# A change to a kernel

A Trainium2 kernel in Tile for eight cores. Each change is traced through the code before it is run; then its result is given, and at the end why.

## The inputs

From the reference program:

~~~python
kernel_name = 'mk_sandwich_d1_jaxref_r8_494994'
~~~

The reference program's inputs, by name, type and shape, before any split over the cores:

~~~text
L0_attn_x: bfloat16 [4, 1024, 128]
L0_attn_w_down_q: bfloat16 [64, 128]
L0_attn_w_down_kv: bfloat16 [64, 128]
L0_attn_w_up_q: bfloat16 [1024, 64]
L0_attn_w_up_k: bfloat16 [1024, 64]
L0_attn_w_up_v: bfloat16 [1024, 64]
L0_attn_w_out: bfloat16 [128, 1024]
L0_attn_ln_scale: bfloat16 [128]
L0_attn_ln_bias: bfloat16 [128]
L0_ffn_router_kernel_DE: bfloat16 [128, 8]
L0_ffn_kernel_gating_EDF: bfloat16 [8, 128, 256]
L0_ffn_kernel_up_EDF: bfloat16 [8, 128, 256]
L0_ffn_kernel_down_EFD: bfloat16 [8, 256, 128]
~~~

## The kernel

This version passes the check below. Parts that the changes do not touch are left out, as marked.

~~~python
import numpy as np
from concourse import bass, mybir
dt = mybir.dt
F16, BF, F32 = dt.float16, dt.bfloat16, dt.float32
ACT = mybir.ActivationFunctionType
ALU = mybir.AluOpType
PSUM = bass.MemoryType.PSUM
EPS = 1e-5
# ... lines 9 to 15 stand in the diff
    inv = 1.0 / 10000.0 ** (np.arange(0, 64, 2, dtype=np.float32) / 64)
    fr = np.outer(np.arange(1024, dtype=np.float32), inv)
    cos = np.concatenate([np.cos(fr), np.cos(fr)], -1)[:, ::2].T
    sin = np.concatenate([np.sin(fr), np.sin(fr)], -1)[:, ::2].T
    C = np.concatenate([cos, cos, cos, cos], 0)
    S = np.concatenate([-sin, sin, -sin, sin], 0)
    tab = np.stack([C, S], 1)
    rope = np.zeros((2, 128, 2, 1024), np.float32)
    for half in range(2):
        for t in range(4):
            own = half * 512 + 4 * np.arange(128) + t
            par = (1 - half) * 512 + 4 * np.arange(128) + t
            rope[half, :, :, OWN_POS[t] * 128 : OWN_POS[t] * 128 + 128] = tab[:, :, own]
# ... lines 29 to 38 left out
def kernel(tc, ins, outs):
# ... lines 40 to 45 left out
    x_d = ins[pre + "x"]
    import contextlib
    st = contextlib.ExitStack()
    with st:
        cp = st.enter_context(tc.tile_pool(name="const", bufs=1))
        wp = st.enter_context(tc.tile_pool(name="work", bufs=4))
        pS = st.enter_context(tc.tile_pool(name="pS", bufs=2, space=PSUM))
# ... lines 53 to 60 stand in the diff
        every_t = [cp.tile([128, 8, n * 128], BF, name=f"every{t}") for t, n in STORES]
        okm = cp.tile([1, 8], F32, name="okm")
        oks = cp.tile([1, 8, 8], F32, name="oks")
        every = [every_t[0][:], every_t[1][:], every_t[2][:, :, 0:128], every_t[2][:, :, 128:256]]
        main = st.enter_context(contextlib.ExitStack())
        cc = main.enter_context(
# ... lines 67 to 73 stand in the diff
        def mm(o, l, r, start=True, stop=True, **kw):
            return nc.tensor.matmul(o, l, r, start=start, stop=stop, **kw)
        def bank(tag="m", dtype=F32):
            if tag == "m":
                return pM.tile([128, 512 if dtype == F32 else 1024], dtype, name="bm", tag="m")
            return {"Y": Y, "pt": Y[:, 256:512].bitcast(F16), "ptb": Y[:, 256:512].bitcast(BF), "ao": Y[:, 128:256], "py": Y[:, 0:128]}[tag]
        Y = pY.tile([128, 512], F32, name="Y")
        held = set()
        def lock(name):
            while name in held:
                yield "hop"
            held.add(name)
# ... lines 86 to 88 left out
        ph = nc.gpsimd.snap(1 - (ppid & 1))
        pr = nc.s_assert_within(ppid >> 1, 0, 3)
        x_sb = cp.tile([128, 8, 128], BF, name="x_sb")
        cst = cp.tile([128, 384], F16, name="cst")
        rope = cp.tile([128, 2, 1024], F16, name="rope")
        xo = x_d[0, bass.ds(half * 512, 512), :].rearrange("(p t) d -> p t d", t=4)
        xp = x_d[0, bass.ds((1 - half) * 512, 512), :].rearrange("(p t) d -> p t d", t=4)
        nc.sync.dma_start(out=x_sb[:, 0:2, :], in_=xo[:, 0:2, :])
        nc.sync.dma_start(out=x_sb[:, 2:4, :], in_=xp[:, 0:2, :])
        epsh = cp.tile([128, 1], F32, name="epsh")
        nc.vector.memset(epsh[:], float(EPS * EPS / (1.0 + EPS)))
# ... lines 100 to 106 left out
        nc.gpsimd.dma_start(out=sbr[:, 0, :], in_=ins[pre + "ln_scale"][:].unsqueeze(0))
        nc.gpsimd.dma_start(out=sbr[:, 1, :], in_=ins[pre + "ln_bias"][:].unsqueeze(0))
        wqk = cp.tile([128, 4, 128], BF, name="wqk")
        nc.sync.dma_start(out=wqk[:, :, 0:64], in_=ins[pre + "w_up_q"][bass.ds(half * 512, 512), :].rearrange("(t p) c -> p t c", p=128))
        nc.sync.dma_start(out=wqk[:, :, 64:128], in_=ins[pre + "w_up_k"][bass.ds(half * 512, 512), :].rearrange("(t p) c -> p t c", p=128))
        nc.sync.dma_start(out=x_sb[:, 4:6, :], in_=xp[:, 2:4, :])
        nc.sync.dma_start(out=x_sb[:, 6:8, :], in_=xo[:, 2:4, :])
        for a in range(2):
            nc.sync.dma_start(
                out=rope[:, :, 512 * a : 512 * a + 512],
                in_=rope_d[bass.ds(half, 1), :, :, 512 * a : 512 * a + 512].rearrange("o p a b -> p (o a) b"),
# ... lines 118 to 120 left out
        cka = cp.tile([128, 8, 65], F16, name="cka")
        ident = cst[:, 0:128]
        perm = cst[:, 128:384]
        identb = cp.tile([128, 128], BF, name="identb")
        nhalf = cp.tile([128, 4], F32, name="nhalf")
        wv = cp.tile([128, 4, 128], BF, name="wv")
        wT = [cp.tile([128, 4, 256], BF, name=f"wT{s}") for s in range(2)]
        kT = [cp.tile([128, 1024], F16, name=f"kT{j}") for j in range(NJ)]
        qT = [cp.tile([128, 4, 2, 256], F16, name=f"qT{j}") for j in range(NJ)]
# ... lines 130 to 135 stand in the diff
            e.memset(qT[j][64:128, :, 0, :], 0.0)
            e.memset(qT[j][0:64, :, 1, :], 0.0)
        nc.gpsimd.memset(wv[:], 0.0)
        nc.gpsimd.tensor_copy(identb[:], ident)
        wdT = cp.tile([128, 128], F16, name="wdT")
        sbf = cp.tile([128, 2], F32, name="sbf")
        bet = cp.tile([128, 1], F32, name="bet")
# ... lines 143 to 145 left out
        def down_weight():
            ps = wps["d"] = bank("m")
            mm(ps[:, 0:128], wdn[:], ident)
            for k in range(2):
                mm(ps[:, 384 + k : 385 + k], sbr[:, k, :], one[:])
            nc.scalar.copy(wdTu[:], ps[:, 0:128])
            nc.vector.tensor_copy(sbf[:], ps[:, 384:386])
            nc.vector.tensor_scalar(wdT[:], ps[:, 0:128], sbf[:, 0:1], float((1.0 + EPS) ** -0.5), ALU.mult, ALU.mult)
            nc.vector.tensor_copy(sb2[:], ps[:, 384:386])
        def down_bias():
            mm(wps["d"][:, 256:257], wdTu[:], sb2[:, 1:2])
        def up_mm(j2):
            ps = wps[j2] = bank("m")
            for k in range(2):
                mm(ps[:, k * 256 : k * 256 + 256], wqk[:, 2 * j2 + k, :], perm)
        def up_copy(j2, s):
            r = slice(64 * s, 64 * s + 64)
            nc.scalar.copy(wT[s][r, 2 * j2 : 2 * j2 + 2, :].rearrange("p a b -> p (a b)"), wps[j2][r, :])
        bsx = cp.tile([128, 8, 6], F32, name="bsx")
        mvx = cp.tile([128, 8, 2], F32, name="mvx")
        rh = cp.tile([128, 8], F32, name="rh")
        ry = cp.tile([128, 8], F32, name="ry")
        xn = cp.tile([128, 8, 128], F16, name="xn")
        xnT = cp.tile([128, 1024], F16, name="xnT")
        cT = cp.tile([128, 1024], F16, name="cT")
        def g_stats(g):
            for i in range(4 * g, 4 * g + 4):
                nc.vector.bn_stats(bsx[:, i, :], x_sb[:, i, :])
            for i in range(4 * g, 4 * g + 4):
                nc.vector.bn_aggr(mvx[:, i, :], bsx[:, i, :])
            s = slice(4 * g, 4 * g + 4)
            nc.scalar.activation(rh[:, s], mvx[:, s, 1], ACT.Sqrt, bias=epsh[:, 0:1])
            nc.vector.reciprocal(rh[:, s], rh[:, s])
        def g_norm(g):
            for i in range(4 * g, 4 * g + 4):
                nc.vector.tensor_scalar(xn[:, i, :], x_sb[:, i, :], mvx[:, i, 0:1], rh[:, i : i + 1], ALU.subtract, ALU.mult)
        def g_trans(g):
            pt = bank("pt")
            for i in range(4 * g, 4 * g + 4):
                nc.tensor.transpose(pt[:, (i % 4) * 128 : (i % 4) * 128 + 128], xn[:, i, :], ident)
            nc.scalar.copy(xnT[:, 512 * g : 512 * g + 512], pt)
# ... lines 187 to 191 left out
        def g_cka(g):
            pt = bank("pt")
# ... lines 194 to 217 left out
        for si, (q0, C) in enumerate(SEGS):
# ... lines 219 to 222 left out
        Sb, Pb, Ob, Onb = {}, {}, {}, {}
        def QK(i):
            if i >= len(blocks):
                return
            si, q0, C, j, b, nb = blocks[i]
            S = Sb[i] = pS.tile([128, 1024], F32, name="S")
# ... lines 229 to 236 left out
        def PV(i):
            si, q0, C, j, b, nb = blocks[i]
# ... lines 239 to 241 left out
                Ob[0] = pO.tile([128, 512], F32, name="O")
            Ov = Ob[0][:, 0 : 2 * nq * 66].rearrange("p (h t c) -> p h t c", h=2, t=nq)
            for kk in range(nk):
                kt = b * nk + kk
                for h in range(2):
                    for t in range(nq):
                        mm(
# ... lines 249 to 255 left out
            if b == nb - 1:
                if j == 0:
                    Onb[si] = wp.tile([128, nq, 512], F16, name="On", bufs=3)
                On = Onb[si]
                t0 = q0 // 128
                rl = rl_all[:, t0 : t0 + nq, 2 * j : 2 * j + 2].rearrange("p t h -> p h t")
                nc.vector.reciprocal(rl, Ov[:, :, :, 64])
                nc.vector.tensor_tensor(
                    On[:, :, j * 128 : j * 128 + 128].rearrange("p t (h c) -> p h t c", h=2),
                    Ov[:, :, :, 0:64],
                    rl.unsqueeze(3).to_broadcast([128, 2, nq, 64]),
                    ALU.mult,
                )
        wo = cp.tile([128, 512], BF, name="wo")
        M = cp.tile([128, 4, 128], F16, name="M")
        wr = cp.tile([128, 8], BF, name="wr")
        wg = cp.tile([128, 8, 256], BF, name="wg")
        wu = cp.tile([128, 8, 256], BF, name="wu")
        wdw = cp.tile([128, 8, 2, 128], BF, name="wdw")
        def late_loads():
            for t in (wo[0:1, 0:1], wr[0:1, 0:1], wg[0:1, 0, 0:1], wu[0:1, 0, 0:1], wdw[0:1, 0, 0, 0:1]):
                nc.vector.tensor_copy(t, cT[0:1, 1023:1024])
            nc.sync.dma_start(out=wo[:], in_=ins[pre + "w_out"][:, bass.ds(half * 512, 512)])
            wv_d = ins[pre + "w_up_v"][bass.ds(half * 512, 512), :].rearrange("(t h p) c -> h p t c", h=2, p=64)
            nc.sync.dma_start(out=wv[0:64, :, 0:64], in_=wv_d[0])
            nc.sync.dma_start(out=wv[64:128, :, 64:128], in_=wv_d[1])
            nc.sync.dma_start(out=wr[:], in_=ins["L0_ffn_router_kernel_DE"][:, :])
            nc.sync.dma_start(out=wg[:], in_=ins["L0_ffn_kernel_gating_EDF"][:, :, :].rearrange("e d f -> d e f"))
            nc.sync.dma_start(out=wu[:], in_=ins["L0_ffn_kernel_up_EDF"][:, :, :].rearrange("e d f -> d e f"))
            nc.sync.dma_start(out=wdw[:], in_=ins["L0_ffn_kernel_down_EFD"][:, :, :].rearrange("e (a p) d -> p e a d", p=128))
        y_sb = cp.tile([128, 4, 128], F32, name="y_sb")
        H = "hop"
        def build_M():
            woT = cp.tile([128, 4, 128], BF, name="woT")
            yield from lock("Y")
            for k in range(4):
                nc.tensor.transpose(bank("ptb")[:, k * 128 : k * 128 + 128], wo[:, k * 128 : k * 128 + 128], identb[:])
            yield H
            nc.vector.tensor_copy(woT[:].rearrange("p a b -> p (a b)"), bank("ptb"))
            yield H
            held.discard("Y")
            ps = bank("m")
# ... lines 298 to 311 stand in the diff
                nc.gpsimd.tensor_scalar(ry[:, t : t + 1], mvx[:, i, 1:2], EPS, None, ALU.add)
            nc.gpsimd.tensor_tensor(ry[:, 0:4], ry[:, 0:4], nhalf[:, 0:4], ALU.pow)
            for t in range(4):
                i = OWN_POS[t]
                nc.gpsimd.tensor_scalar(y_sb[:, t, :], x_sb[:, i, :], mvx[:, i, 0:1], ry[:, t : t + 1], ALU.subtract, ALU.mult)
        def late_units():
            for j in range(NJ):
                yield from lock("Y")
                unit(j, False, 3, tags=("Y",))
                yield H
                held.discard("Y")
        def out_proj(On, t, mid=None):
            yield from lock("Y")
            pt = bank("pt")
            for j in range(NJ):
                nc.tensor.transpose(pt[:, j * 128 : j * 128 + 128], On[:, t, j * 128 : j * 128 + 128], ident)
            yield H
            OnT = wp.tile([128, 4, 128], F16, name="OnT")
            nc.vector.tensor_copy(OnT[:].rearrange("p a b -> p (a b)"), pt[:])
            if mid:
                mid()
            yield H
            ao_ps = bank("ao")
            for j in range(NJ):
# ... lines 336 to 369 stand in the diff
            t, n = STORES[k]
            ov = out[:, :, :].flatten_outer_dims().rearrange("(r p t) d -> p r t d", r=8, p=128)
            nc.sync.dma_start(out=ov[:, :, t : t + n, :], in_=every_t[k][:].rearrange("p r (t d) -> p r t d", t=n))
        def ln_rstd(src, res):
            bs = wp.tile([128, 6], F32, name="bs")
            mv = wp.tile([128, 2], F32, name="mv", bufs=8)
            r = wp.tile([128, 1], F32, name="r", bufs=8)
            nc.vector.bn_stats(bs[:], src)
            yield 200
            nc.vector.bn_aggr(mv[:], bs[:])
            yield 100
            nc.vector.tensor_scalar(r[:], mv[:, 1:2], EPS, None, ALU.add)
            nc.gpsimd.tensor_tensor(r[:], r[:], nhalf[:, 0:1], ALU.pow)
            res[:] = [mv[:, 0:1], r[:]]
            yield H
# ... lines 385 to 391 stand in the diff
            yield from tail_rest(ao, t, mine, lambda: publish(t))
        def tail_rest(ao, t, dest, done):
            st_ = []
            yield from ln_rstd(ao[:], st_)
            held.discard("Y")
            x1 = wp.tile([128, 128], F32, name="x1")
            nc.vector.tensor_scalar(x1[:], ao[:], st_[0], st_[1], ALU.subtract, ALU.mult)
            yield 256
            nc.vector.tensor_add(x1[:], x1[:], x_sb[:, OWN_POS[t], :])
            yield 200
            yield from ln_rstd(x1[:], st_)
            th = wp.tile([128, 128], F16, name="th")
            nc.vector.tensor_scalar(th[:], x1[:], st_[0], st_[1], ALU.subtract, ALU.mult)
            yield H
            yield from lock("Y")
            pt = bank("pt")
            nc.tensor.transpose(pt[:, 0:128], th[:], ident)
            yield H
            tT = wp.tile([128, 128], F16, name="tT")
            nc.vector.tensor_copy(tT[:], pt[:, 0:128])
            yield H
            mm(bank("ao")[:, 0:8], tT[:], wr[:])
            W = wp.tile([128, 8], F32, name="W")
            def router():
                yield H
                lg = wp.tile([128, 8], F32, name="lg")
                nc.vector.tensor_copy(lg[:], bank("ao")[:, 0:8])
                yield 70
                srt = wp.tile([128, 8], F32, name="srt")
                nc.vector.max(srt[:], lg[:])
                yield 70
                nm = wp.tile([128, 1], F32, name="nm")
                nc.vector.tensor_scalar(nm[:], srt[:, 0:1], -1.0, None, ALU.mult)
                yield H
                held.discard("Y")
                ex = wp.tile([128, 8], F32, name="ex")
                sm = wp.tile([128, 1], F32, name="sm")
                nc.scalar.activation(ex[:], srt[:], ACT.Exp, bias=nm[:, 0:1], accum_out=sm[:, 0:1])
                yield H
                d = wp.tile([128, 1], F32, name="d")
                nc.vector.reciprocal(sm[:], sm[:])
                yield 70
                nc.vector.scalar_tensor_tensor(d[:], ex[:, 1:2], -1.0, sm[:], ALU.add, ALU.mult)
                yield H
                tt = wp.tile([128, 1], F32, name="tt")
                nc.scalar.activation(tt[:], d[:], ACT.Tanh, scale=-0.5)
                yield H
                w2 = wp.tile([128, 2], F32, name="w2")
                W2 = wp.tile([128, 8], F32, name="W2")
                nc.vector.tensor_scalar(w2[:, 0:1], tt[:], -0.25, 0.25, ALU.mult, ALU.add)
                nc.vector.tensor_scalar(w2[:, 1:2], tt[:], 0.5, None, ALU.mult)
                yield 140
                nc.vector.tensor_scalar(W2[:], lg[:], srt[:, 1:2], w2[:, 0:1], ALU.is_ge, ALU.mult)
                nc.vector.tensor_scalar(W[:], lg[:], srt[:, 0:1], w2[:, 1:2], ALU.is_equal, ALU.mult)
                yield 140
                nc.vector.tensor_add(W[:], W[:], W2[:])
                yield H
                state["w"] = True
            state = {}
            bg.append(router())
            yield from lock("experts")
            acc = wp.tile([128, 128], F32, name="acc")
            pgu, tg, hh = {}, {}, {}
            for e in range(9):
                if e < 8:
                    p = pgu[e] = bank("m")
                    for f in range(2):
                        mm(p[:, f * 128 : f * 128 + 128], wg[:, e, f * 128 : f * 128 + 128], tT[:])
                    for f in range(2):
                        mm(p[:, 256 + f * 128 : 384 + f * 128], wu[:, e, f * 128 : f * 128 + 128], tT[:])
                    tg[e] = wp.tile([128, 256], F16, name="tg")
                    nc.scalar.activation(tg[e][:], p[:, 0:256], ACT.Tanh, scale=0.5)
                if e >= 1:
                    p, t_ = pgu.pop(e - 1), tg.pop(e - 1)
                    nc.vector.scalar_tensor_tensor(t_[:], t_[:], 1.0, p[:, 0:256], ALU.add, ALU.mult)
                    yield 330
                    hh[e - 1] = wp.tile([128, 256], F16, name="hh", bufs=9)
                    nc.vector.tensor_mul(hh[e - 1][:], t_[:], p[:, 256:512])
                    yield 330
                yield H
            while not state.get("w"):
                yield H
            pys = []
            acc1 = wp.tile([128, 128], F32, name="acc1")
            for a in range(3):
                if a < 2:
                    pys.append(bank("m"))
                    for n in range(4 * a, 4 * a + 4):
                        for f in range(2):
                            mm(pys[a][:, (n % 4) * 128 : (n % 4) * 128 + 128], hh[n][:, f * 128 : f * 128 + 128], wdw[:, n, f, :], start=(f == 0), stop=(f == 1))
                if a > 0:
                    for n in range(4 * a - 4, 4 * a):
                        py = pys[a - 1][:, (n % 4) * 128 : (n % 4) * 128 + 128]
                        ac = (acc, acc1)[n % 2]
                        if n < 2:
                            nc.vector.tensor_scalar(ac[:], py, W[:, n : n + 1], None, ALU.mult)
                        else:
                            nc.vector.scalar_tensor_tensor(ac[:], py, W[:, n : n + 1], ac[:], ALU.mult, ALU.add)
                        yield 263
                if a < 2:
                    yield H
            nc.vector.tensor_add(acc[:], acc[:], acc1[:])
            yield H
            held.discard("experts")
            yield from ln_rstd(acc[:], st_)
            nc.vector.tensor_scalar(acc[:], acc[:], st_[0], st_[1], ALU.subtract, ALU.mult)
# ... lines 498 to 712 stand in the diff
            nc.vector.reduce_sum(bad[:], oks[:].rearrange("p a b -> p (a b)"), axis=mybir.AxisListType.X)
            nc.vector.tensor_scalar(badi[:], bad[:], 65535.5, None, ALU.is_lt)
        def fallback():
            V = nc.vector
            fin = cp.tile([128, 4, 128], BF, name="fin")
            allf = cp.tile([128, 8, 512], BF, name="allf")
            aos = [cp.tile([128, 128], F32, name=f"ao_f{t}") for t in range(4)]
            for t in range(4):
                nc.gpsimd.tensor_copy(aos[t][:], y_sb[:, t, :])
            with tc.For_i(0, 2, 1) as hh:
                if True:
                    r = bass.ds(hh * 512, 512)
# ... lines 725 to 736 left out
                    for j in range(NJ):
# ... lines 738 to 741 left out
                    for t in range(4):
                        c0 = OWN_POS[t] * 128
                        u, o = c0 // 256, c0 % 256
                        On = wp.tile([128, 512], F16, name="Onf", bufs=2)
                        for j in range(NJ):
                            for h in range(2):
                                S = pS.tile([128, 1024], F32, name="S")
                                for c in range(2):
                                    mm(S[:, c * 512 : c * 512 + 512], qT[j][:, u, h, o : o + 128], kT[j][:, c * 512 : c * 512 + 512])
                                mx = wp.tile([128, 1], F32, name="mx")
                                V.reduce_max(mx[:], S[:], axis=mybir.AxisListType.X)
                                V.tensor_scalar(mx[:], mx[:], -0.125, None, ALU.mult)
                                P = wp.tile([128, 1024], BF, name="P")
                                l = wp.tile([128, 1], F32, name="lf")
                                nc.scalar.activation(P[:], S[:], ACT.Exp, bias=mx[:, 0:1], scale=0.125, accum_out=l[:, 0:1])
                                pt = bank("m", BF)
                                for kt in range(8):
                                    nc.tensor.transpose(pt[:, kt * 128 : kt * 128 + 128], P[:, kt * 128 : kt * 128 + 128], identb[:])
                                PT = wp.tile([128, 1024], BF, name="PTf", bufs=2)
                                V.tensor_copy(PT[:], pt[:])
                                O = pO.tile([128, 512], F32, name="O")
                                for kt in range(8):
                                    mm(O[:, 0:64], PT[:, kt * 128 : kt * 128 + 128], cka[:, kt, 0:64], start=(kt == 0), stop=(kt == 7))
                                V.reciprocal(l[:], l[:])
# ... lines 766 to 768 left out
                        V.tensor_add(aos[t][:], bank("ao"), aos[t][:])
# ... lines 770 to 774 left out
            with tc.collective(replica_groups=[list(range(8))], shared_outs=[allf[:]], sems=1) as c2:
                inc = c2.remote_dma_broadcast_einops(allf[:], fin[:].rearrange("p t d -> p (t d)"), remote_sem=c2.sems[0], repeat="R p f -> S p R f")
                c2.wait_inc(c2.sems[0], inc, acquire=[allf[:]])
            ov = out[:, :, :].flatten_outer_dims().rearrange("(r p t) d -> p r (t d)", r=8, p=128)
            nc.gpsimd.dma_start(out=ov, in_=allf[:])
        bg = []
        def run_bg(budget):
            live = list(bg)
            while live and budget > 0:
                for g in list(live):
                    try:
                        c = next(g)
                    except StopIteration:
                        bg.remove(g)
                        live.remove(g)
                        continue
                    if c == H:
                        live.remove(g)
                    else:
                        budget -= c
# ... lines 795 to 823 left out
        nblk = len(blocks)
# ... lines 825 to 827 left out
        for i, (si, q0, C, j, b, nb) in enumerate(blocks):
            if b == 0 and si in first_unit and i > 0:
                todo.append((i, j, False, first_unit[si]))
            if si == 0 and i > 3:
                todo.append((i, j, True, b))
        for i in range(nblk + 1):
            if i < nblk:
# ... lines 835 to 841 left out
            while todo and (todo[0][0] <= i + LOOK and n < 2 or i > 9 and n < 1 and (i < 19 or i % 2 == 0)):
                _, j, isk, u = todo.pop(0)
                unit(j, isk, u, tags=("m", "m", "Y") if i < 13 else ("m",))
# ... lines 845 to 849 left out
                make_xc()
            if i == 12:
                bg.append(build_M())
            run_bg(1000)
            if not closes or i >= 32:
                PV(i - 1)
# ... lines 856 to 866 stand in the diff
            store(k)
        guard_flag()
        any_bad = nc.values_load(badi[0:1, 0:1])
        main.close()
        with tc.If(any_bad, preferred_fallthrough_block=False):
            fallback()
~~~

## The check

Each version is built for the chip and then run in the instruction-level simulator with its race detector on. The run must end, and the outputs must be finite and agree with the reference within bounds. A version can fail by a data race, a semaphore race, a deadlock, NaN or inf, wrong values, a read of memory that it has not written, or a refusal by the build. The simulator fills memory that was never written with NaN and refuses most reads of bytes that still belong to an earlier tile. Tile gives a tile its slot at its first write; tiles of one tag take their slots in the order in which the code first writes them, while other ready work may be reordered; a deadlock over slots is found when the kernel is built.

## Change 1, to the kernel above

~~~diff
--- before.py
+++ after.py
@@ -9,7 +9,7 @@
 NJ = 4
 OWN_POS = [0, 1, 6, 7]
 PAR_POS = [2, 3, 4, 5]
-SEGS = [(256, 256), (0, 128), (128, 128), (512, 256), (768, 256)]
+SEGS = [(256, 256), (0, 128), (128, 128), (512, 128), (768, 128), (640, 128), (896, 128)]
 def input_shard_spec():
     return {"L0_attn_x": (("core_a", "core_b"), None, None)}
 def _tables():
@@ -53,8 +53,8 @@
         pO = st.enter_context(tc.tile_pool(name="pO", bufs=1, space=PSUM))
         pM = st.enter_context(tc.tile_pool(name="pM", bufs=2, space=PSUM))
         pY = st.enter_context(tc.tile_pool(name="pY", bufs=1, space=PSUM))
-        snd = [cp.tile([128, 2, 128], F16, name=f"snd{k}") for k in range(2)]
-        rcv = [cp.tile([128, 8, 256], F16, name=f"rcv{k}") for k in range(2)]
+        snd = [cp.tile([128, n * 128], F16, name=f"snd{k}") for k, n in enumerate((2, 1, 1))]
+        rcv = [cp.tile([128, 8, n * 128], F16, name=f"rcv{k}") for k, n in enumerate((2, 1, 1))]
         mine = cp.tile([128, 4, 128], BF, name="mine")
         PIECES = [(0, 1), (1, 1), (2, 1), (3, 1)]
         STORES = [(0, 1), (1, 1), (2, 2)]
@@ -67,7 +67,7 @@
             tc.collective(
                 replica_groups=[list(range(8))],
                 shared_outs=[r[:] for r in rcv] + [e[:] for e in every_t] + [oks[:]],
-                sems=7,
+                sems=8,
             )
         )
         main.enter_context(tc.manual_schedule())
@@ -130,6 +130,8 @@
         nc.vector.memset(wT[0][64:128], 0.0)
         nc.vector.memset(wT[1][0:64], 0.0)
         nc.gpsimd.memset(nhalf[:], -0.5)
+        ones = cp.tile([128, 1], F16, name="ones")
+        nc.gpsimd.memset(ones[:], 1.0)
         nc.gpsimd.memset(cka[:, :, 64:65], 1.0)
         for j in range(NJ):
             e = nc.vector if j == 0 else nc.gpsimd
@@ -298,14 +300,13 @@
             for k in range(4):
                 mm(ps[:, k * 128 : k * 128 + 128], wv[:, k, :], woT[:, k, :])
             nc.vector.tensor_copy(M[:].rearrange("p a b -> p (a b)"), ps[:])
-        xc = cp.tile([128, 2, 128], F32, name="xc")
-        vx2 = cp.tile([128, 2], F32, name="vx2")
-        x1m = cp.tile([128, 2, 128], F32, name="x1m")
+        xc = cp.tile([128, 128], F32, name="xc")
+        vx2 = cp.tile([128, 1], F32, name="vx2")
+        x1m = cp.tile([128, 128], F32, name="x1m")
         def make_xc():
-            for t in range(2):
-                i = OWN_POS[2 + t]
-                nc.gpsimd.tensor_scalar(xc[:, t, :], x_sb[:, i, :], mvx[:, i, 0:1], None, ALU.subtract)
-            nc.gpsimd.tensor_scalar(vx2[:], mvx[:, 6:8, 1], 1.0 + EPS, None, ALU.add)
+            i = OWN_POS[3]
+            nc.gpsimd.tensor_scalar(xc[:], x_sb[:, i, :], mvx[:, i, 0:1], None, ALU.subtract)
+            nc.gpsimd.tensor_scalar(vx2[:], mvx[:, i, 1:2], 1.0 + EPS, None, ALU.add)
         def make_y():
             for t in range(4):
                 i = OWN_POS[t]
@@ -336,34 +337,37 @@
                 mm(ao_ps[:, 0:128], OnT[:, j, :], M[:, j, :], start=(j == 0), stop=(j == NJ - 1))
             yield H
         def send_partial(On, k):
+            n = (2, 1, 1)[k]
             yield from lock("Y")
             pt = Y[:].bitcast(F16)
-            for t in range(2):
+            for t in range(n):
                 for j in range(NJ):
                     nc.tensor.transpose(pt[:, (4 * t + j) * 128 : (4 * t + j) * 128 + 128], On[:, t, j * 128 : j * 128 + 128], ident)
             yield H
             OnT = wp.tile([128, 8, 128], F16, name="OnT2", bufs=1)
-            nc.vector.tensor_copy(OnT[:].rearrange("p a b -> p (a b)"), pt)
-            yield H
-            yield H
-            for t in range(2):
+            nc.vector.tensor_copy(OnT[:, 0 : 4 * n, :].rearrange("p a b -> p (a b)"), pt[:, 0 : 512 * n])
+            yield H
+            if n > 1:
+                yield H
+            for t in range(n):
                 for j in range(NJ):
                     mm(Y[:, t * 128 : t * 128 + 128], OnT[:, 4 * t + j, :], M[:, j, :], start=(j == 0), stop=(j == NJ - 1))
             yield H
-            nc.vector.tensor_copy(snd[k][:].rearrange("p t d -> p (t d)"), Y[:, 0:256])
+            nc.vector.tensor_copy(snd[k][:], Y[:, 0 : 128 * n])
             yield H
             held.discard("Y")
-            inc = cc.remote_dma_broadcast_einops(rcv[k][:], snd[k][:].rearrange("p t d -> p (t d)"), remote_sem=cc.sems[k], repeat="R p f -> S p R f")
+            inc = cc.remote_dma_broadcast_einops(rcv[k][:], snd[k][:], remote_sem=cc.sems[k], repeat="R p f -> S p R f")
             cc.wait_inc(cc.sems[k], inc, acquire=[rcv[k][:]])
-        def add_partial(yr, t, n):
-            r = rcv[t // 2][:].rearrange("p (a b) f -> p a b f", b=2)
-            c = (t % 2) * 128
-            rv = r[:, bass.ds(pr, 1), bass.ds(ph, 1), c : c + n * 128]
-            y3 = y_sb[:, t : t + n, :].rearrange("p t d -> p (t d)")
-            nc.gpsimd.tensor_add(yr[:].rearrange("p t d -> p (t d)").unsqueeze(1).unsqueeze(1), y3.unsqueeze(1).unsqueeze(1), rv)
+            sent.add(k)
+        sent = set()
+        def add_partial(yr, t):
+            r = rcv[max(0, t - 1)][:].rearrange("p (a b) f -> p a b f", b=2)
+            c = 128 if t == 1 else 0
+            rv = r[:, bass.ds(pr, 1), bass.ds(ph, 1), c : c + 128]
+            nc.gpsimd.tensor_add(yr.unsqueeze(1).unsqueeze(1), y_sb[:, t, :].unsqueeze(1).unsqueeze(1), rv)
         def publish(k):
             t, n = PIECES[k]
-            sem = cc.sems[2 + k]
+            sem = cc.sems[3 + k]
             inc = cc.remote_dma_broadcast_einops(every[k], mine[:, t : t + n, :].rearrange("p t d -> p (t d)"), remote_sem=sem, repeat="R p f -> S p R f")
             cc.wait_inc(sem, inc, acquire=[every[k]])
         def store(k):
@@ -385,7 +389,7 @@
             yield H
         def tail(On, ti, t):
             yr = wp.tile([128, 1, 128], F32, name="yr")
-            yield from out_proj(On, ti, lambda: add_partial(yr, t, 1))
+            yield from out_proj(On, ti, lambda: add_partial(yr[:, 0, :], t))
             ao = wp.tile([128, 128], F32, name="ao")
             nc.vector.tensor_add(ao[:], bank("ao"), yr[:, 0, :])
             yield 200
@@ -498,215 +502,186 @@
             yield 256
             nc.vector.tensor_add(dest[:, t, :], acc[:], x1[:])
             done()
+        OnTl = cp.tile([128, 4, 128], F16, name="OnTl")
+        yrl = cp.tile([128, 128], F32, name="yrl")
+        def early_last(On):
+            while 2 not in sent:
+                yield H
+            yield from lock("Y")
+            for j in range(NJ - 1):
+                nc.tensor.transpose(bank("pt")[:, j * 128 : j * 128 + 128], On[:, 0, j * 128 : j * 128 + 128], ident)
+            add_partial(yrl[:], 3)
+            yield H
+            nc.vector.tensor_copy(OnTl[:, 0:3, :].rearrange("p a b -> p (a b)"), bank("pt")[:, 0:384])
+            yield H
         def last_tail(On):
             V = nc.vector
-            yr = cp.tile([128, 2, 128], F32, name="yr2")
-            add_partial(yr, 2, 2)
+            while early in bg:
+                run_bg(1000)
             nc.scalar.activation(dummy[:], epsh[:], ACT.Silu)
-            OnT = []
-            for t in range(2):
-                pt = bank("m", F16)
-                for j in range(NJ):
-                    nc.tensor.transpose(pt[:, j * 128 : j * 128 + 128], On[:, t, j * 128 : j * 128 + 128], ident)
-                o = wp.tile([128, 4, 128], F16, name="OnT")
-                V.tensor_copy(o[:].rearrange("p a b -> p (a b)"), pt[:, 0:512])
-                OnT.append(o)
-            run_bg(1000)
-            guard_rows()
-            for t in range(2):
-                for j in range(NJ):
-                    mm(Y[:, t * 128 : t * 128 + 128], OnT[t][:, j, :], M[:, j, :], start=(j == 0), stop=(j == NJ - 1))
-            ao = cp.tile([128, 2, 128], F32, name="ao2")
-            V.tensor_add(ao[:].rearrange("p t d -> p (t d)"), Y[:, 0:256], yr[:].rearrange("p t d -> p (t d)"))
-            guard_count(bank("m"))
-            def ln2(src, name):
-                bs = cp.tile([128, 2, 6], F32, name=name + "b")
-                mv = cp.tile([128, 2, 2], F32, name=name + "m")
-                r = cp.tile([128, 2], F32, name=name + "r")
-                for t in range(2):
-                    V.bn_stats(bs[:, t, :], src[:, t, :])
-                for t in range(2):
-                    V.bn_aggr(mv[:, t, :], bs[:, t, :])
-                V.tensor_scalar(r[:], mv[:, :, 1], EPS, None, ALU.add)
-                nc.gpsimd.tensor_tensor(r[:], r[:], nhalf[:, 0:2], ALU.pow)
-                return mv, r
-            def norm2(dst, src, mr):
-                mv, r = mr
-                for t in range(2):
-                    V.tensor_scalar(dst[:, t, :], src[:, t, :], mv[:, t, 0:1], r[:, t : t + 1], ALU.subtract, ALU.mult)
+            pt3 = pS.tile([128, 1024], F32, name="S")[:].bitcast(F16)
+            nc.tensor.transpose(pt3[:, 0:128], On[:, 0, 384:512], ident)
+            V.tensor_copy(OnTl[:, 3, :], pt3[:, 0:128])
+            aop = bank("ao")
+            for j in range(NJ):
+                mm(aop, OnTl[:, j, :], M[:, j, :], start=(j == 0), stop=(j == NJ - 1))
+            ao = cp.tile([128, 128], F32, name="ao2")
+            V.tensor_add(ao[:], aop, yrl[:])
+            held.discard("Y")
             warm = pS.tile([128, 1024], F32, name="S")
             for k in range(18):
                 mm(warm[:, (k % 2) * 512 : (k % 2) * 512 + 512], ident, xnT[:, 0:512])
-            x1 = cp.tile([128, 2, 128], F32, name="x12")
-            cj = cp.tile([128, 2, 128], F32, name="cj")
-            cov = cp.tile([128, 2], F32, name="cov")
-            mv1, r1 = ln2(ao, "l1")
+            bs = cp.tile([128, 6], F32, name="l1b")
+            mv = cp.tile([128, 2], F32, name="l1m")
+            r1 = cp.tile([128, 1], F32, name="l1r")
+            V.bn_stats(bs[:], ao[:])
+            V.bn_aggr(mv[:], bs[:])
+            V.tensor_scalar(r1[:], mv[:, 1:2], EPS, None, ALU.add)
+            nc.gpsimd.tensor_tensor(r1[:], r1[:], nhalf[:, 0:1], ALU.pow)
+            x1 = cp.tile([128, 128], F32, name="x12")
+            cj = cp.tile([128, 128], F32, name="cj")
+            cov = cp.tile([128, 1], F32, name="cov")
+            V.tensor_tensor_reduce(cj[:], ao[:], xc[:], 2.0 / 128.0, 0.0, ALU.mult, ALU.add, cov[:])
             run_bg(1000)
-            for t in range(2):
-                V.tensor_tensor_reduce(cj[:, t, :], ao[:, t, :], xc[:, t, :], 2.0 / 128.0, 0.0, ALU.mult, ALU.add, cov[:, t : t + 1])
-            v2 = cp.tile([128, 2], F32, name="v2")
-            r2 = cp.tile([128, 2], F32, name="r2")
+            v2 = cp.tile([128, 1], F32, name="v2")
+            r2 = cp.tile([128, 1], F32, name="r2")
             V.scalar_tensor_tensor(v2[:], r1[:], -EPS, cov[:], ALU.mult, ALU.add)
-            for t in range(2):
-                V.scalar_tensor_tensor(v2[:, t : t + 1], v2[:, t : t + 1], r1[:, t : t + 1], vx2[:, t : t + 1], ALU.mult, ALU.add)
-            nc.gpsimd.tensor_tensor(r2[:], v2[:], nhalf[:, 0:2], ALU.pow)
-            norm2(x1, ao, (mv1, r1))
+            V.scalar_tensor_tensor(v2[:], v2[:], r1[:], vx2[:], ALU.mult, ALU.add)
+            nc.gpsimd.tensor_tensor(r2[:], v2[:], nhalf[:, 0:1], ALU.pow)
+            V.tensor_scalar(x1[:], ao[:], mv[:, 0:1], r1[:], ALU.subtract, ALU.mult)
             V.tensor_add(x1[:], x1[:], xc[:])
-            th = cp.tile([128, 2, 128], F16, name="th2")
-            for t in range(2):
-                V.tensor_scalar(th[:, t, :], x1[:, t, :], r2[:, t : t + 1], None, ALU.mult)
+            th = cp.tile([128, 128], F16, name="th2")
+            V.tensor_scalar(th[:], x1[:], r2[:], None, ALU.mult)
+            guard_rows()
             run_bg(1000)
             pt = bank("pt")
-            for t in range(2):
-                nc.tensor.transpose(pt[:, t * 128 : t * 128 + 128], th[:, t, :], ident)
-            tT = cp.tile([128, 256], F16, name="tT2")
-            V.tensor_copy(tT[:], pt[:, 0:256])
+            nc.tensor.transpose(pt[:, 0:128], th[:], ident)
+            tT = cp.tile([128, 128], F16, name="tT2")
+            V.tensor_copy(tT[:], pt[:, 0:128])
             while bg:
                 run_bg(1000)
-            pl = Y[:, 0:16]
-            for t in range(2):
-                mm(pl[:, 8 * t : 8 * t + 8], tT[:, t * 128 : t * 128 + 128], wr[:])
-            sg, pu = {}, {}
+            pl = Y[:, 0:8]
+            mm(pl, tT[:], wr[:])
+            sg, pu, hh = {}, {}, {}
             def gates(k):
                 pg = pS.tile([128, 1024], F32, name="S")
                 for e in (2 * k, 2 * k + 1):
                     for f in range(2):
-                        c = (e % 2) * 512 + f * 256
-                        mm(pg[:, c : c + 256], wg[:, e, f * 128 : f * 128 + 128], tT[:])
-                sg[k] = wp.tile([128, 1024], F16, name="sg")
-                for h in range(2):
-                    nc.scalar.activation(sg[k][:, 512 * h : 512 * h + 512], pg[:, 512 * h : 512 * h + 512], ACT.Silu)
-            def ups(e):
-                p = pu[e] = bank("m")
-                for f in range(2):
-                    mm(p[:, f * 256 : f * 256 + 256], wu[:, e, f * 128 : f * 128 + 128], tT[:])
-            lg = cp.tile([128, 2, 8], F32, name="lg2")
-            srt = cp.tile([128, 2, 8], F32, name="srt2")
-            ex = cp.tile([128, 2, 8], F32, name="ex2")
-            dn = cp.tile([128, 2, 8], F32, name="dn2")
-            sm = cp.tile([128, 2], F32, name="sm2")
-            d = cp.tile([128, 2], F32, name="d2")
-            tt = cp.tile([128, 2], F32, name="tt2")
-            w2 = cp.tile([128, 2, 2], F32, name="w22")
-            W = cp.tile([128, 2, 8], F32, name="W2")
-            W2 = cp.tile([128, 2, 8], F32, name="W22")
-            hh, py = {}, {}
-            def mul(e):
-                hh[e] = wp.tile([128, 512], F16, name="hh2", bufs=8)
-                V.tensor_mul(hh[e][:], sg[e // 2][:, (e % 2) * 512 : (e % 2) * 512 + 512], pu[e][:])
-            def down(e):
-                if e % 2 == 0:
-                    py["b"] = pO.tile([128, 512], F32, name="O") if e % 4 == 0 else Y
-                p = py[e] = py["b"][:, (e % 2) * 256 : (e % 2) * 256 + 256]
-                for t in range(2):
+                        c = (e % 2) * 256 + f * 128
+                        mm(pg[:, c : c + 128], wg[:, e, f * 128 : f * 128 + 128], tT[:])
+                sg[k] = wp.tile([128, 512], F16, name="sg")
+                nc.scalar.activation(sg[k][:], pg[:, 0:512], ACT.Silu)
+            def ups(k, move=False):
+                p = bank("m")
+                for e in (2 * k, 2 * k + 1):
                     for f in range(2):
-                        mm(p[:, t * 128 : t * 128 + 128], hh[e][:, f * 256 + t * 128 : f * 256 + t * 128 + 128], wdw[:, e, f, :], start=(f == 0), stop=(f == 1))
-            acc = cp.tile([128, 2, 128], F32, name="acc2")
-            accp = cp.tile([128, 2, 128], F32, name="accp")
-            bs3 = cp.tile([128, 2, 6], F32, name="bs3")
-            mv3 = cp.tile([128, 2, 2], F32, name="mv3")
-            r3 = cp.tile([128, 2], F32, name="r3")
-            def add(e, t):
-                p = py[e][:, t * 128 : t * 128 + 128]
+                        c = (e % 2) * 256 + f * 128
+                        mm(p[:, c : c + 128], wu[:, e, f * 128 : f * 128 + 128], tT[:])
+                pu[k] = p
+                if move:
+                    pu[k] = wp.tile([128, 512], F16, name="pus")
+                    nc.scalar.copy(pu[k][:], p[:])
+            lg = cp.tile([128, 8], F32, name="lg2")
+            srt = cp.tile([128, 8], F32, name="srt2")
+            ex = cp.tile([128, 8], F32, name="ex2")
+            dn = cp.tile([128, 8], F32, name="dn2")
+            sm = cp.tile([128, 1], F32, name="sm2")
+            d = cp.tile([128, 1], F32, name="d2")
+            tt = cp.tile([128, 1], F32, name="tt2")
+            w2 = cp.tile([128, 1], F32, name="w22")
+            W = cp.tile([128, 8], F32, name="W2")
+            W2 = cp.tile([128, 8], F32, name="W22")
+            py = {}
+            def mul(k):
+                hh[k] = wp.tile([128, 512], F16, name="hh2")
+                V.tensor_mul(hh[k][:], sg[k][:], pu[k][:])
+            def down(k):
+                if k % 2 == 0:
+                    py["b"] = pO.tile([128, 512], F32, name="O") if k == 0 else Y
+                for e in (2 * k, 2 * k + 1):
+                    p = py[e] = py["b"][:, (e % 4) * 128 : (e % 4) * 128 + 128]
+                    for f in range(2):
+                        c = (e % 2) * 256 + f * 128
+                        mm(p, hh[k][:, c : c + 128], wdw[:, e, f, :], start=(f == 0), stop=(f == 1))
+            acc = cp.tile([128, 128], F32, name="acc2")
+            accp = cp.tile([128, 128], F32, name="accp")
+            bs3 = cp.tile([128, 6], F32, name="bs3")
+            mv3 = cp.tile([128, 2], F32, name="mv3")
+            r3 = cp.tile([128, 1], F32, name="r3")
+            def add(e):
                 if e == 0:
-                    V.tensor_scalar(acc[:, t, :], p, W[:, t, 0:1], None, ALU.mult)
+                    V.tensor_scalar(acc[:], py[e], W[:, 0:1], None, ALU.mult)
                 else:
-                    V.scalar_tensor_tensor(acc[:, t, :], p, W[:, t, e : e + 1], acc[:, t, :], ALU.mult, ALU.add)
+                    V.scalar_tensor_tensor(acc[:], py[e], W[:, e : e + 1], acc[:], ALU.mult, ALU.add)
             def aw(e):
-                w = accp if e == 1 else wp.tile([128, 2, 128], F32, name="aw")
-                for t in range(2):
-                    nc.scalar.mul(w[:, t, :], py[e][:, t * 128 : t * 128 + 128], W[:, t, e : e + 1])
+                w = accp if e == 1 else wp.tile([128, 128], F32, name="aw")
+                nc.scalar.mul(w[:], py[e], W[:, e : e + 1])
                 if e != 1:
-                    for t in range(2):
-                        nc.gpsimd.tensor_add(accp[:, t, :], accp[:, t, :], w[:, t, :])
-            for t in range(2):
-                nc.gpsimd.tensor_scalar(x1m[:, t, :], x1[:, t, :], mvx[:, OWN_POS[2 + t], 0:1], None, ALU.add)
+                    nc.gpsimd.tensor_add(accp[:], accp[:], w[:])
+            nc.gpsimd.tensor_scalar(x1m[:], x1[:], mvx[:, OWN_POS[3], 0:1], None, ALU.add)
             gates(0)
-            V.tensor_copy(lg[:].rearrange("p t e -> p (t e)"), pl)
-            for t in range(2):
-                V.max(srt[:, t, :], lg[:, t, :])
-            V.tensor_tensor(ex[:], srt[:], srt[:, :, 0:1].to_broadcast([128, 2, 8]), ALU.subtract)
+            ups(0)
+            V.tensor_copy(lg[:], pl)
+            V.max(srt[:], lg[:])
+            V.tensor_tensor(ex[:], srt[:], srt[:, 0:1].to_broadcast([128, 8]), ALU.subtract)
             nc.scalar.activation(ex[:], ex[:], ACT.Tanh, scale=0.5)
-            ups(0)
-            ups(1)
+            guard_count(pO.tile([128, 512], F32, name="O"))
             gates(1)
             mul(0)
             V.tensor_scalar(dn[:], ex[:], -1.0, 1.0, ALU.mult, ALU.add)
+            ups(1)
+            V.reciprocal(dn[:], dn[:])
+            guard_send()
+            gates(2)
+            V.scalar_tensor_tensor(ex[:], ex[:], 1.0, dn[:], ALU.add, ALU.mult)
             ups(2)
+            V.reduce_sum(sm[:], ex[:], axis=mybir.AxisListType.X)
+            V.reciprocal(sm[:], sm[:])
+            V.scalar_tensor_tensor(d[:], ex[:, 1:2], -1.0, sm[:], ALU.add, ALU.mult)
+            nc.scalar.activation(tt[:], d[:], ACT.Tanh, scale=-0.5)
+            down(0)
             mul(1)
-            V.reciprocal(dn[:], dn[:])
+            gates(3)
+            V.tensor_tensor(W2[:], lg[:], srt[:, 1:2].to_broadcast([128, 8]), ALU.is_ge)
+            V.tensor_tensor(W[:], lg[:], srt[:, 0:1].to_broadcast([128, 8]), ALU.is_equal)
+            V.tensor_scalar(w2[:], tt[:], -0.5, 0.5, ALU.mult, ALU.add)
             ups(3)
-            gates(2)
+            down(1)
+            V.tensor_scalar(W[:], W[:], tt[:, 0:1], None, ALU.mult)
+            V.scalar_tensor_tensor(W[:], W2[:], w2[:, 0:1], W[:], ALU.mult, ALU.add)
             mul(2)
-            V.scalar_tensor_tensor(ex[:], ex[:], 1.0, dn[:], ALU.add, ALU.mult)
-            ups(4)
+            aw(1)
+            aw(3)
+            down(2)
             mul(3)
-            V.reduce_sum(sm[:], ex[:], axis=mybir.AxisListType.X)
-            ups(5)
-            V.reciprocal(sm[:], sm[:])
-            down(0)
-            V.scalar_tensor_tensor(d[:], ex[:, :, 1], -1.0, sm[:], ALU.add, ALU.mult)
-            nc.scalar.activation(tt[:], d[:], ACT.Tanh, scale=-0.5)
-            gates(3)
-            V.tensor_tensor(W2[:], lg[:], srt[:, :, 1:2].to_broadcast([128, 2, 8]), ALU.is_ge)
-            V.tensor_tensor(W[:], lg[:], srt[:, :, 0:1].to_broadcast([128, 2, 8]), ALU.is_equal)
-            mul(4)
-            down(1)
-            ups(6)
-            V.tensor_scalar(w2[:, :, 0], tt[:], -0.5, 0.5, ALU.mult, ALU.add)
-            V.tensor_tensor(W[:], W[:], tt[:].unsqueeze(2).to_broadcast([128, 2, 8]), ALU.mult)
-            V.tensor_tensor(W2[:], W2[:], w2[:, :, 0:1].to_broadcast([128, 2, 8]), ALU.mult)
-            mul(5)
-            V.tensor_add(W[:], W[:], W2[:])
-            down(2)
             down(3)
-            ups(7)
-            aw(1)
-            add(0, 0)
-            mul(6)
-            add(0, 1)
-            down(4)
-            mul(7)
-            down(5)
-            guard_send()
-            aw(3)
-            add(2, 0)
-            add(2, 1)
-            down(6)
+            add(0)
+            add(2)
             aw(5)
-            down(7)
             for e in (4, 6, 7):
-                for t in range(2):
-                    add(e, t)
-            for t in range(2):
-                V.tensor_add(acc[:, t, :], acc[:, t, :], accp[:, t, :])
-            for t in range(2):
-                V.bn_stats(bs3[:, t, :], acc[:, t, :])
-            for t in range(2):
-                V.bn_aggr(mv3[:, t, :], bs3[:, t, :])
-            for t in range(2):
-                V.tensor_scalar(r3[:, t : t + 1], mv3[:, t, 1:2], EPS, None, ALU.add)
-                nc.gpsimd.tensor_tensor(r3[:, t : t + 1], r3[:, t : t + 1], nhalf[:, 0:1], ALU.pow)
-            for t in range(2):
-                V.tensor_scalar(acc[:, t, :], acc[:, t, :], mv3[:, t, 0:1], r3[:, t : t + 1], ALU.subtract, ALU.mult)
-                V.tensor_add(mine[:, 2 + t, :], acc[:, t, :], x1m[:, t, :])
-                publish(2 + t)
+                add(e)
+            V.tensor_add(acc[:], acc[:], accp[:])
+            V.bn_stats(bs3[:], acc[:])
+            V.bn_aggr(mv3[:], bs3[:])
+            V.tensor_scalar(r3[:], mv3[:, 1:2], EPS, None, ALU.add)
+            nc.gpsimd.tensor_tensor(r3[:], r3[:], nhalf[:, 0:1], ALU.pow)
+            V.tensor_scalar(acc[:], acc[:], mv3[:, 0:1], r3[:], ALU.subtract, ALU.mult)
+            V.tensor_add(mine[:, 3, :], acc[:], x1m[:])
+            publish(3)
         RANGE = (1e-30, 1e30)
         okt = cp.tile([128, 64], F32, name="okt")
         okf = cp.tile([128, 64], F16, name="okf")
-        ones = cp.tile([128, 1], F16, name="ones")
         bad = cp.tile([1, 1], F32, name="bad")
         badi = cp.tile([1, 1], dt.int32, name="badi")
         def guard_rows():
             rl = rl_all[:].rearrange("p a b -> p (a b)")
-            nc.gpsimd.memset(ones[:], 1.0)
-            nc.gpsimd.tensor_scalar(okt[:], rl, RANGE[0], RANGE[1], ALU.max, ALU.min)
+            nc.vector.tensor_scalar(okt[:], rl, RANGE[0], RANGE[1], ALU.max, ALU.min)
             nc.vector.tensor_tensor(okf[:], okt[:], rl, ALU.is_equal)
         def guard_count(ps):
             mm(ps[0:1, 0:64], ones[:], okf[:])
             nc.vector.reduce_sum(okm[:], ps[0:1, 0:64].rearrange("p (a b) -> p a b", a=8), axis=mybir.AxisListType.X)
         def guard_send():
-            sem = cc.sems[6]
+            sem = cc.sems[7]
             inc = cc.remote_dma_broadcast_einops(oks[:], okm[:], remote_sem=sem, repeat="R p f -> S p R f")
             cc.wait_inc(sem, inc, acquire=[oks[:]])
         def guard_flag():
@@ -856,11 +831,14 @@
             si, q0, C, j, b, nb = blocks[i - 1]
             if j == NJ - 1 and closes:
                 On = Onb[si]
-                if si in (0, 3):
-                    bg.insert(0, send_partial(On, si // 3))
-                elif si in (1, 2):
-                    bg.append(tail(On, 0, si - 1))
-        last_tail(Onb[4])
+                if si in (0, 3, 5):
+                    bg.insert(0, send_partial(On, si // 2))
+                elif si in (1, 2, 4):
+                    bg.append(tail(On, 0, si // 2 if si > 2 else si - 1))
+            if i == nblk - 2:
+                early = early_last(Onb[6])
+                bg.insert(0, early)
+        last_tail(Onb[6])
         while bg:
             run_bg(1000)
         for k in range(3):
~~~

### Trace

1. The hunks in order.
 - `SEGS`: five segments become seven; the two 256-wide ones at 512 and 768 are each split.
 - `snd`/`rcv`: three buffers, widths 256, 128, 128.
 - `sems=7` becomes 8.
 - `ones`: created and memset early.
 - `xc`, `vx2`, `x1m`: position 7 only.
 - `send_partial`: count `n`, then `sent.add(k)`. `add_partial` picks one `rcv`. `publish` uses `cc.sems[3 + k]`.
 - `tail`: new `add_partial` signature.
 - `early_last` and `OnTl`, `yrl`: new; takes lock "Y".
 - `last_tail`: rewritten for one tile; tags S, m, O, Y, sg, hh2, aw.
 - guard: `guard_rows` on VectorE, the count into an O tile, `cc.sems[7]`.
 - main loop: new segment mapping and the insertion of `early`.

2. Semaphores and indices. Partials use sems 0, 1, 2; publishes 3, 4, 5, 6; the guard 7: eight distinct, matching `sems=8`. `si // 2` for 0, 3, 5 gives 0, 1, 2. The tails give t = 0 (si 1), 1 (si 2), 2 (si 4). Segment 4 starts at 768, which is position 6 = `OWN_POS[2]`; segment 6 at 896 is position 7 = `OWN_POS[3]`. Segments 3 and 5 are positions 4 and 5, the partner's t = 2 and 3. `rcv[max(0, t - 1)]` gives 0, 0, 1, 2 with offsets 0, 128, 0, 0, each inside its width. These agree.

3. Block count. A 1024-column S tile with two heads gives 4 key blocks for 256 queries and 2 for 128, so old: 16+8+8+16+16 = 64; new: 16 + 6×8 = 64. The hard-coded `i` thresholds keep their range. Segments 3, 4, 5, 6 hold blocks 32-39, 40-47, 48-55, 56-63.

4. Does `early_last` read On columns before they are written? `if i == nblk - 2` is i = 62, after `PV(61)`. Block 61 is segment 6, j = (61-56)//2 = 2, b = 1, so columns 0 to 383 of `Onb[6]` exist. The generator transposes only `range(NJ - 1)`, exactly those. Column group 3 is written by PV(63) at i = 64, and `On[:, 0, 384:512]` is read in `last_tail`, later. Closed.

5. Is rcv[2] read before its arrival wait? `while 2 not in sent: yield H` holds `add_partial(yrl[:], 3)` back until `send_partial` has written `cc.wait_inc(cc.sems[k], inc, acquire=[rcv[k][:]])`. Closed by that guard.

6. Is rcv[1] read too early by the tail with t = 2? No such guard exists there. Segment 3 closes at i = 40 and its send goes to the head of `bg`; the tail of segment 4 is appended at i = 48, and its `add_partial` runs while holding Y. Suppose segment 2's tail started at i = 33: transposes at 33, copy 34, matmul 35, ln 36, then Y free, th, Y again, logits, and by estimate the router frees Y about 44. On that estimate the send then takes Y at 45, copies 46, matmuls 47, copies out 48, and sends at 49, before the tail takes Y. The Y lock itself then puts the tail after the send. Only a competitor holding Y through 48 would reverse this; none is visible.

7. Can the locks hang the Python loop? `early_last` finishes still holding "Y". `while early in bg: run_bg(1000)` ends because the send and the routers release Y without needing "experts" first. No bg step runs between the generator's end and the `held.discard("Y")` after `V.tensor_add(ao[:], aop, yrl[:])`. Other tails resume after that. Closed.

8. `pt = bank("pt")` in `last_tail` takes Y without the lock, after two `run_bg(1000)` calls. Would it overwrite a pending transpose of segment 4's tail? That tail's second Y use is only estimated, near i = 55-60, and `early` can take Y only after the send of segment 5 has finished. By then the tail is in its expert loop, which uses tag m. Closed on the traced schedule.

9. On slots, `bufs=3`. `Onb[6]` is first written at i = 58 and reuses `Onb[3]`'s slot, whose last transposes come near i = 45. `Onb[5]` at i = 50 reuses `Onb[2]`, read before then. `Onb[4]` at 42 reuses `Onb[1]`. Readers precede the new writers in the written order.

10. PSUM in the end phase. Pools are 4 + 1 + 2 + 1 = 8 banks, unchanged. Tag m: ups(2) needs ups(0) released by `mul(0)`, written earlier; ups(3) needs ups(1), released by `mul(1)` before it. S: `pt3`, `warm`, gates(0) to gates(3) each wait on a slot whose last access is already written. O: `guard_count` takes it, `reduce_sum` reads it, then `down(0)` takes a new one; segment 6's last O was read in PV(63). `down(2)` writes Y after `pl` was copied to `lg`. No cycle.

11. Accumulation. The Trainium skill's PSUM page says a `first_mm` clears written-bits of the whole bank in the written quadrants. `aop` accumulates four matmuls with nothing else into Y between; each `down` pair runs start then stop before the next. Columns are disjoint. Finite and right.

12. Slots in wp, four by default: sg 4 uses, hh2 4, aw 2. `pus` is never reached, since `move` stays False. GpSimd operands (`xc`, `x1m`, `accp`, `yrl`, `rcv`) are all SBUF; the same skill page bars GpSimd from PSUM, and none is given it. `pt3` is F16 from F16 input, as a transpose needs. `ones` is memset before `guard_count`; `okf` is written in `guard_rows`, after PV(63).

13. Arithmetic. `w2 = 0.5 - 0.5*tt`, `W = eq*tt + ge*w2`: the old formula. Layout of gates and ups is e*256 + f*128 in both and in `down`. `accp` gets experts 1, 3, 5 and `acc` gets 0, 2, 4, 6, 7: all eight. `vx2` reads `mvx[:, 7, 1]`.

14. Query unit 3: is qT for 768 written before its first use, now at block 40 in place of 48? `unit` writes it from the `todo` list, but `first_unit` is left out. Nothing printed shows it late; the question stays open.

15. Space: most tiles halve; the new `OnTl` is 1 KiB. No concern.

16. Weighing. Names, indices, semaphores, slots and banks all close. The riskiest new access is the read of `rcv[2]`, closed by `while 2 not in sent`. The unguarded read of `rcv[1]` closes by lock order, and the earlier use of query unit 3 rests on unseen lines. A pass is forecast.

Verdict before the run: it passes the check (chance of passing: 75 in 100).

### Result

The version passed the check.

## Why change 1 passed

A near version read memory that it had not written, or went out of bounds:

~~~text
concourse.bass_interp.WorkerFailure: Worker process crashed during simulation: 1 (exit code 1), 5 (exit code 1)
Worker 1 raised RuntimeError: Attempt to read data for sbuf tensor rcv2_117 (id: 11) accessed memory that's uninitialized
(The other workers' errors are in this exception's `raised`, and on stderr.)
~~~

From that version to this one:

~~~diff
--- before.py
+++ after.py
@@ -359,4 +359,6 @@
             inc = cc.remote_dma_broadcast_einops(rcv[k][:], snd[k][:], remote_sem=cc.sems[k], repeat="R p f -> S p R f")
             cc.wait_inc(cc.sems[k], inc, acquire=[rcv[k][:]])
+            sent.add(k)
+        sent = set()
         def add_partial(yr, t):
             r = rcv[max(0, t - 1)][:].rearrange("p (a b) f -> p a b f", b=2)
@@ -504,4 +506,6 @@
         yrl = cp.tile([128, 128], F32, name="yrl")
         def early_last(On):
+            while 2 not in sent:
+                yield H
             yield from lock("Y")
             for j in range(NJ - 1):
~~~

The easiest place to break is the read of `rcv[2]` in `early_last`. That generator is put at the head of `bg` when `i == nblk - 2`, while `send_partial` for segment 5 runs as a generator too, and its progress depends on when it gets the "Y" lock.

The settled rule on `cc.wait_inc` decides it: the call here only declares a coming count, and of the reads and writes of the `acquire=` buffers only the later ones wait for it. A read of `rcv[2]` traced before `cc.wait_inc(cc.sems[k], inc, acquire=[rcv[k][:]])` therefore waits for nothing.

Here `sent.add(k)` follows that call, and `while 2 not in sent:` keeps `early_last` from taking "Y" and calling `add_partial(yrl[:], 3)` until it has been made.

The near version lacks exactly these lines. Its message names `rcv2_117` as read while uninitialized. The message gives no instruction, but `add_partial` with t = 3 is the only printed reader of `rcv[2]`, since `max(0, t - 1)` is 2 there. `add_partial` runs there while "Y" is held, and `send_partial` calls `cc.wait_inc` in the same step in which it releases "Y". So `early_last` must have taken "Y" before the segment 5 send, and the read was traced ahead of its wait. The lock alone did not give the order.

The reads of `rcv[0]` and `rcv[1]` have no such guard; in this run their order held.

On a chip. No chip run of this version is shown, and a pass in the simulator leaves that open.

The trace in hindsight. The forecast was right. Step 5 decided it: it names `while 2 not in sent: yield H` as what holds the `rcv[2]` read behind `cc.wait_inc`, and the near version's run confirms it.

One sentence of step 7 is false: "No bg step runs between the generator's end and the `held.discard("Y")`". When `early` ends, `run_bg` only removes it and goes on, in the same call, to step the other generators in `live`. This did no harm, because "Y" is still in `held` and none of them can take it.

Steps 6 and 8 rested on estimated block numbers such as "about 44" and "near i = 55-60", which depend on left-out lines of the loop. Steps 6 and 16 also credit the Y lock with the order of the `rcv[1]` read, which is too strong: the lock keeps two holders apart but does not say which comes first. The pass settles the doubt of step 6 on `rcv[1]` for this schedule, and the open question of step 14 on query unit 3.

To carry over. When a generator that reads a receive buffer is queued beside the generator that sends and declares its wait, check that something forces the `cc.wait_inc` call to be traced before the read; a shared lock gives no such order by itself.
